# A change to a kernel

A Trainium2 kernel in raw Bass. Each change is traced through the code before it is run; then its result is given, and at the end why.

## The inputs

The reference program's inputs, by name, type and shape:

~~~text
x: float32 [8, 128, 512]
itok_B_3_7: int32 [8]
itok_Bx16_0_63: int32 [8, 16]
itok_B_207_1644: int32 [8]
L0_cond_A: float32 [8, 512, 16]
L0_cond_B: float32 [8, 16, 512]
L0_attn_weight_qkv: float32 [6144, 512]
L0_attn_weight_proj: float32 [512, 4096]
L0_cond2_Wq: float32 [4096, 512]
L0_cond2_Wk: float32 [1024, 512]
L0_cond2_Wv: float32 [1024, 512]
L0_cond2_Wo: float32 [512, 4096]
L0_cond2_q_norm_w: float32 [128]
L0_cond2_k_norm_w: float32 [128]
L0_cond2_k_cache: float32 [64, 32, 8, 128]
L0_cond2_v_cache: float32 [64, 32, 8, 128]
L0_ffn_W_base: float32 [512, 512]
L0_ffn_b_base: float32 [512]
L0_ffn_W_gate: float32 [8, 512]
L0_ffn_A: float32 [8, 16, 512]
L0_ffn_B: float32 [8, 512, 16]
~~~

## The kernel

This version passes the check below. Parts that the changes do not touch are left out, as marked.

~~~python
from contextlib import ExitStack
import numpy as np
import concourse.bass as bass
from concourse import mybir
F32 = mybir.dt.float32
F32R = mybir.dt.float32r
BF16 = mybir.dt.bfloat16
I32 = mybir.dt.int32
U32 = mybir.dt.uint32
ALU = mybir.AluOpType
ACT = mybir.ActivationFunctionType
AX = mybir.AxisListType
P = 128
N = 8
HID = 512
NC_ = HID // P
R = 16
G = 8
HG = 4
# ... lines 20 to 25 left out
E = 8
# ... lines 27 to 30 left out
QW = HG * P
PW = QW + 2 * P
TILES_W = 10
# ... lines 34 to 37 left out
def block_program(nc, x, ids_adapter, table_pages, cache_len, lora_a, lora_b, w_qkv, w_proj, wq, wk, wv, wo,
# ... lines 39 to 42 left out
    with ctx:
        def at(name, shape, dt, kb):
            return nc.alloc_sbuf_tensor_at(name, shape, dt, offset=base0 + int(kb * KB))
        def sem(name):
# ... lines 47 to 52 stand in the diff
        wpT_lo = at("wpT_lo", [P, HG, HID], F32R, 160)
        prod = at("prod", [P, 2, HG, P], F32, 28)
        xin = at("xin", [P, N, HID], F32, 32)
# ... lines 56 to 95 left out
        x2T_hi = at("x2T_hi", [P, NC_, N, P], F32R, 0)
        x2T_lo = at("x2T_lo", [P, NC_, N, P], F32R, 16)
        y = at("y", [P, N, HID], F32, 32)
        wo_hi = at("wo_hi", [P, 2, HG, HID], F32R, 48)
        wo_lo = at("wo_lo", [P, 2, HG, HID], F32R, 64)
# ... lines 101 to 105 left out
        qT_hi = at("qT_hi", [P, QW], F32R, 114)
        qT_lo = at("qT_lo", [P, QW], F32R, 116)
        rope_a = at("rope_a", [P, HG + 1, P], F32, 118)
# ... lines 109 to 111 left out
        wa_hi = at("wa_hi", [P, 2, NC_, PW], F32R, 136)
        wa_lo = at("wa_lo", [P, 2, NC_, PW], F32R, 160)
        wa_turn = at("wa_turn", [P, 2, NC_, PW], F32, 160)
        wo_turn = at("wo_turn", [P, 2, HG, HID], F32, 64)
# ... lines 116 to 142 left out
        before = at("before", [P, E, E], F32, 182)
        ident = at("ident", [P, P], F32, 205)
# ... lines 145 to 162 left out
        ps_a = ctx.enter_context(nc.psum_tensor("ps_a", [P, 2 * HID], F32))
        ps_b = ctx.enter_context(nc.psum_tensor("ps_b", [P, 2 * HID], F32))
        ps_t = [ctx.enter_context(nc.psum_tensor(f"ps_t{i}", [P, HID], F32)) for i in range(2)]
        ps_q = ctx.enter_context(nc.psum_tensor("ps_q", [P, HID], F32))
        ps_o = ctx.enter_context(nc.psum_tensor("ps_o", [P, HID], F32))
# ... lines 168 to 229 left out
        fo_lo = sem("fo_lo")
# ... lines 231 to 237 left out
        zt_lo = sem("zt_lo")
# ... lines 239 to 243 left out
        x2t_lo = sem("x2t_lo")
# ... lines 245 to 262 left out
        s_read = sem("s_read")
# ... lines 264 to 277 left out
        rq_done = sem("rq_done")
        kv_copied = sem("kv_copied")
        sqq_done = sem("sqq_done")
# ... lines 281 to 291 left out
        f_done = sem("f_done")
        lw_in = sem("lw_in")
# ... lines 294 to 300 stand in the diff
        yt_full = sem("yt_full")
        yt_done = sem("yt_done")
# ... lines 303 to 313 left out
        x2b = sem("x2b")
        eb_ok = sem("eb_ok")
# ... lines 316 to 322 stand in the diff
                w = [f"L{i}" for i in range(7) if i // 2 + 1 == n] + [f"Y{i}" for i in range(2) if N - 2 + i == n]
            nxt = not (last and n == N - 1)
# ... lines 325 to 329 left out
        def t_index(n, name, last):
            i = sum(len(groups_of(m, last)) for m in range(n)) + groups_of(n, last).index(name)
            return i, (PRO + i) % 2
        END = (G - 1) * PER_G + PRO + sum(len(groups_of(n, True)) for n in range(N))
        def yt_bank(n):
            return ps_t[(END + n) % 2]
        def base_bank(n):
            return (ps_q[:, :], ps_a[:, 0:HID], ps_a[:, HID:2 * HID])[n % 3]
        def hw_bank(n):
            return ps_b[:, (n % 2) * HID + 2 * P:(n % 2) * HID + 3 * P]
        LATE_DMAS = 3 + E
        TB_ANGLES = 16
# ... lines 342 to 348 stand in the diff
        def t_pos(i, name):
            return T_RING.index((i, name))
        def t_freed(i, name):
            kind, j = name[0], int(name[1])
            if kind == "W":
                return w_done, j + 1
            if kind == "V":
# ... lines 356 to 370 stand in the diff
            one = bass.ds(wpar, 1)
            if t < 6:
                return wa[:, one, :, t * P:(t + 1) * P].rearrange("p a c m -> p (a c) m")
            return wo_t[:, one, :, :].rearrange("p a h (j q b) -> p (a h) q j b", j=4, q=4)[:, :, t - 6, :, :]
        def hi_lo_target(name, g, kpar1, lo):
            if name == "q":
                return (qT_hi, qT_lo)[lo][:, :], HID
            if name[0] == "Y":
                return (x2T_hi, x2T_lo)[lo][:, :, int(name[1]), :], HID
# ... lines 380 to 393 left out
        def wait_alone(eng, s, value):
            eng.wait_ge(s, value)
            eng.sem_inc(waits_alone, 1)
        block = ctx.enter_context(nc.Block())
        @block.sync
        def _(sp):
            for n in range(0, N, 2):
                sp.dma_start(xin[:, n:n + 2, :], x[n:n + 2].rearrange("n b i -> b n i")).then_inc(x_in[n // 2], 16)
            def load_w(g):
                blocks = w_qkv[g * 6 * P:(g + 1) * 6 * P, :].rearrange("(k b) (c i a) -> i b c k a", b=32, c=NC_, i=4)
                for i in range(4):
                    sp.dma_start(wblk[32 * i:32 * i + 32, :, :, :], blocks[i]).then_inc(wq_in[g % 2], 16)
            def load_wp(g):
                sp.dma_start(wpraw[g % 2][:], w_proj[:, g * QW:(g + 1) * QW].rearrange("(t p) e -> p t e", p=P)
                             ).then_inc(wp_in[g % 2], 16)
            sp.dma_start(araw[:], lora_a.rearrange("a (p j) r -> p a (j r)", j=NC_)).then_inc(araw_in, 16)
            sp.dma_start(wraw[:], w_qkv[0:6 * P, :].rearrange("(t p) o -> p t o", p=P)).then_inc(wq_in[0], 16)
# ... lines 411 to 417 left out
            sp.wait_ge(w_done, 6)
            load_w(2)
# ... lines 420 to 426 stand in the diff
                    src = wk[bass.ds(g * P, P), :]
                elif t == HG + 1:
                    src = wv[bass.ds(g * P, P), :]
                else:
                    src = wo[(t - 6) * P:(t - 5) * P, bass.ds(g * QW, QW)]
                if t < 6:
# ... lines 433 to 441 stand in the diff
                             ).then_inc(kst_in[g % 2], 16)
            def stage_v(g, q):
                sp.dma_start(vst_d[g % 2][:, q, :, :],
                             v_cache[:, :, g, :].rearrange("a (f u q) d -> (a f) u q d", f=2, q=4)[:, :, q, :]
                             ).then_inc(vst_in[g % 2], 16)
            def scatter(g, h):
                sp.wait_ge(fo_lo, HG * g + h + 1)
# ... lines 449 to 453 left out
            for g in range(G):
# ... lines 455 to 465 left out
                if g == 2:
                    for n in range(N):
                        sp.wait_ge(mask_ok, n + 1)
# ... lines 469 to 485 stand in the diff
                    load_tables(1, 1)
            for s in range(N):
                sp.wait_ge(out2_done, N * (G - 1) + s + 1)
                sp.dma_start(x2_d[s], xin[:, s, :]).then_inc(x2_out[s % 2], 16)
            def step(g, n, last):
                J = g * N + n
                base = g * PER_G + PRO
                if g == 0 and n == 0:
                    wait_alone(sp, t_full, base)
                    load_wtile(g + 1, 0, 0)
                    load_wtile(g + 1, 1, 1)
                for t in tiles_of(n, last):
                    if t + 2 < TILES_W:
                        wait_alone(sp, wt_turned, g * TILES_W + t + 1)
                        load_wtile(g + 1, t + 2, t % 2)
                    elif g + 2 < G:
                        wait_alone(sp, wt_turned, g * TILES_W + t + 1)
                        load_wtile(g + 2, t + 2 - TILES_W, t % 2)
                if not last and n < 4:
# ... lines 505 to 508 left out
                    stage_k(g + 1, n)
                    stage_v(g + 1, n)
                if not (last and n >= N - 2):
                    wait_alone(sp, s_read, J * 4 + 4 + 2)
# ... lines 513 to 542 left out
        def _(pool):
            pool.memset(ident[:], 0.0).then_inc(ident_ok, 1)
# ... lines 545 to 640 left out
            def stats_q(J, par):
                wait_alone(pool, sqq_done, (J + 1) * HG + 1)
# ... lines 643 to 647 left out
                pool.tensor_scalar(qs[:, par, :], rs[:, par, 0:HG], -SCALE, None, ALU.mult).then_inc(st_done, 1)
            def k_low(J):
# ... lines 650 to 658 stand in the diff
                more = not (last and n >= N - 2)
                g2, n2 = (g, n + 2) if n < N - 2 else (g + 1, n + 2 - N)
# ... lines 661 to 670 left out
                pool.tensor_tensor(v_lo[:, 0:KC, :], vraw[:, par, :, :], v_hi[:, 0:KC, :].bitcast(F32),
                                   ALU.subtract).then_inc(vc_lo, 1)
                wait_alone(pool, vs_hi, J + 1)
                pool.tensor_tensor(v_lo[:, KC, :], kvown[:, 1, :], v_hi[:, KC, :].bitcast(F32), ALU.subtract
# ... lines 675 to 678 left out
                for t in tiles_of(n_of, g_of == G - 1)[:1] if g_of >= 0 else []:
                    wait_alone(pool, wt_hi, g_of * TILES_W + t + 1)
                    pool.tensor_tensor(w_dst(wa_lo, wo_lo, (g_of + 1) % 2, t),
                                       w_dst(wa_turn, wo_turn, (g_of + 1) % 2, t),
                                       w_dst(wa_hi, wo_hi, (g_of + 1) % 2, t).bitcast(F32),
                                       ALU.subtract).then_inc(wt_lo_pool, 1)
# ... lines 685 to 690 stand in the diff
                    stats_q(J + 1, 1 - par)
            for g in range(G - 1):
# ... lines 693 to 714 left out
        def _(pe):
            pe.wait_ge(ident_ok, 2)
            def x_transposes(n):
# ... lines 718 to 720 left out
                for c in range(NC_):
                    mm = pe.transpose(ps_t[n % 2][:, c * P:(c + 1) * P], xin[:, n, c * P:(c + 1) * P], ident[:])
                mm.then_inc(xt_full, 1)
            def lora_b_product(h):
                pe.wait_ge(xt_act, 4 * h + 4)
                for c in range(NC_):
                    mm = pe.matmul(ps_b[:, h * HID:(h + 1) * HID], bselT[:, c, :],
                                   xT[:, c, 4 * h:4 * h + 4, :].rearrange("p n b -> p (n b)"),
                                   start=(c == 0), stop=(c == NC_ - 1))
                mm.then_inc(zT_full, 1)
            def ring(i, name, srcs):
                pos = t_pos(i, name)
                if pos >= 2:
                    freed, count = t_freed(*T_RING[pos - 2])
                    pe.wait_ge(freed, count)
                for c, src in enumerate(srcs):
                    mm = pe.transpose(ps_t[pos % 2][:, c * P:(c + 1) * P], src, ident[:])
                return mm
            def w_group(t):
                if t == 0:
                    pe.wait_ge(wq_in[0], 16)
                ring(0, f"W{t}", [wraw[:, t, c * P:(c + 1) * P] for c in range(NC_)]).then_inc(w_full, 1)
            def v_group(t):
                if t == 0:
                    pe.wait_ge(wq_in[1], 16)
                ring(0, f"V{t}", [wraw1[:, t, c * P:(c + 1) * P] for c in range(NC_)]).then_inc(w_full, 1)
            def p_group(g, h):
                if h == 0:
                    pe.wait_ge(wp_in[g % 2], 16 * (g // 2 + 1))
                ring(g, f"P{h}", [wpraw[g % 2][:, ot, h * P:(h + 1) * P] for ot in range(NC_)]).then_inc(p_full, 1)
            def z_group(i, j):
# ... lines 752 to 761 stand in the diff
                elif g == 1:
                    pe.wait_ge(w_done, 6 + t + 1)
                elif t == 0:
                    pe.wait_ge(w_turned, 4 * (g - 1))
                if g >= 1 and t == 0:
                    pe.wait_ge(fo_lo, HG * (g - 1) + 3)
                if g >= 1 and t == 4:
                    pe.wait_ge(fo_lo, HG * g)
                for j in range(NC_):
                    mm = pe.matmul(ps_a[:, t * P:(t + 1) * P], wT[g % 2][:, j, t * P:(t + 1) * P], aall[:, j, :],
                                   start=(j == 0), stop=(j == NC_ - 1))
                if t == 5:
                    mm.then_inc(fold_full, 1)
            def mix_product(g):
# ... lines 776 to 779 left out
                for h in range(HG):
                    mm = pe.matmul(o[:, h * P:(h + 1) * P], folded[:, h, :], folded[:, 4, :], start=True, stop=True)
                mm.then_inc(mix_full, 1)
# ... lines 783 to 792 left out
            def fold_out(g, h):
                if h == 0:
                    pe.wait_ge(fvs_ok, g + 1)
                if h >= 2:
                    pe.wait_ge(fo_lo, HG * g + h - 1)
                pe.wait_ge(p_lo, HG * g + h + 1)
                mm3(pe, f_bank(h), fvs_hi[:, :], fvs_lo[:, :], wpT_hi[:, h, :], wpT_lo[:, h, :], True, True
                    ).then_inc(fo_full, 1)
            def z_out(i, s):
                g = i - 1
                k0, k1 = Z_FIRST[s], Z_FIRST[s] + s // 2
                if s == 0:
                    pe.wait_ge(fv_in[g % 2], 16 * 16 * (g // 2 + 1))
                pe.wait_ge(zt_lo, 5 * g + k1 // 4 + 1)
                if N * g + s >= 2:
                    pe.wait_ge(out2_done, N * g + s - 1)
                for k in range(k0, k1 + 1):
                    tp = k - k0
                    mm = mm3(pe, o_bank(s), zT_hi[:, k, :], zT_lo[:, k, :], fv[g % 2][:, tp, 0, :],
                             fv[g % 2][:, tp, 1, :], k == k0, k == k1)
# ... lines 813 to 822 stand in the diff
                    pe.transpose(ps_a[:, 0:P], ident[:], ident[:])
            chosen = choose[:, :, :].rearrange("p n r -> p (n r)")
            idle_products(24)
# ... lines 826 to 829 left out
            for c in range(NC_):
                mm = pe.matmul(ps_o[:, c * P:(c + 1) * P], ball[:, c * P:(c + 1) * P], chosen, start=True, stop=True)
            mm.then_inc(bt_full, 1)
# ... lines 833 to 839 left out
            for j in range(NC_):
                mm = pe.transpose(ps_q[:, j * P:(j + 1) * P], araw_j[:, j, :, :].rearrange("p a r -> p (a r)"), ident[:])
            mm.then_inc(at_full, 1)
            lora_b_product(1)
            pe.wait_ge(at_done, 1)
            for c in range(NC_):
                mm = pe.matmul(ps_a[:, c * P:(c + 1) * P], aT[:, 32 * c:32 * c + 32, :].rearrange("q p j -> q (p j)"),
                               chosen, start=True, stop=True)
            mm.then_inc(as_full, 1)
# ... lines 849 to 851 left out
            for n in range(N):
                mm = pe.matmul(ps_o[:, n * R:(n + 1) * R], zlT[:, n, :], ident[:, n * R:(n + 1) * R],
                               start=True, stop=True)
            mm.then_inc(zl_full, 1)
# ... lines 856 to 885 left out
            for i in range(1, G):
# ... lines 887 to 913 left out
                z_out(i, 4)
# ... lines 915 to 919 left out
                z_out(i, 5)
# ... lines 921 to 923 left out
                z_out(i, 6)
                z_out(i, 7)
            def transposed(idx, bank, outs_ins):
                pe.wait_ge(t_lo, idx + 1)
                for o, i in outs_ins:
                    mm = pe.transpose(ps_t[bank][:, o * P:(o + 1) * P], i, ident[:])
                return mm.then_inc(t_full, 1)
            def project_q(n, wpar, cs):
                for c in cs:
                    wh, wl = (w[:, bass.ds(wpar, 1), c, 0:QW].rearrange("p a m -> p (a m)") for w in (wa_hi, wa_lo))
# ... lines 934 to 954 stand in the diff
            z_group(G, 2)
            x2_transposes(0)
            z_out(G, 2)
            z_group(G, 3)
# ... lines 959 to 985 stand in the diff
                pe.transpose(ps_k, rope_a[:, HG, :], ident[:]).then_inc(kt_full, 1)
            def values(cs, own_group, last_head_group):
                for c in cs:
# ... lines 989 to 992 left out
                    mm = mm3(pe, ps_o[:, :], v_hi[:, c, :], v_lo[:, c, :], pT_hi[:, c, :], pT_lo[:, c, :],
                             c == 0, c == KC)
                if cs[-1] == KC:
                    mm.then_inc(pv_full, 1)
            def out_proj(wpar, heads):
                for h in heads:
                    wh, wl = (w[:, bass.ds(wpar, 1), h, :].rearrange("p a m -> p (a m)") for w in (wo_hi, wo_lo))
                    mm = mm3(pe, ps_o[:, :], oT_hi[:, h, :], oT_lo[:, h, :], wh, wl, h == 0, h == HG - 1)
                if heads[-1] == HG - 1:
                    mm.then_inc(f_full, 1)
            own_k(0)
            def late_group(i, bank, t):
# ... lines 1005 to 1010 left out
                elif t == 5:
                    pe.wait_ge(t_lo, i + 1)
                    for c in range(NC_):
                        mm = pe.transpose(ps_t[bank][:, c * P:c * P + E], gateraw[:, c:HID:NC_],
                                          ident[0:E, 0:E])
                    mm.then_inc(t_full, 1)
# ... lines 1017 to 1019 left out
            def step(g, n, first, last):
# ... lines 1021 to 1024 left out
                first = first and n == 0
# ... lines 1026 to 1033 left out
                def scores(h, halves=(0, 1)):
                    s, q = ps_s[h % 2], slice(h * P, (h + 1) * P)
                    if 0 in halves:
                        pe.wait_ge(s_read, J * 4 + h + 1)
# ... lines 1038 to 1041 left out
                    if 1 in halves:
                        if h == 0:
                            pe.wait_ge(kt_lo, J + 1)
                        mm3(pe, s[:, HID:HID + HALF], qT_hi[:, q], qT_lo[:, q], kT_hi[:, par, HALF:KEYS],
# ... lines 1046 to 1049 left out
                pe.wait_ge(t_lo, start + (2 if first else 0))
# ... lines 1051 to 1061 left out
                if not first:
                    pe.wait_ge(f_done, J)
# ... lines 1064 to 1069 stand in the diff
                    if n == N - 1:
                        pe.wait_ge(wt_lo_pool, g * N + 6)
                    project_q(n1, wpar1, [0, 1])
                probs_group(0)
                scores(2)
                if nxt:
                    project_q(n1, wpar1, [2, 3])
                probs_group(1)
                scores(3)
                if not nxt:
                    pe.wait_ge(sqq_done, G * N * HG + 1)
                    base_product(0)
                    pe.wait_ge(s_read, G * N * HG + 2)
                    gate(0)
                if not first:
# ... lines 1085 to 1087 left out
                    project_kv(n1, wpar1)
                probs_group(2)
# ... lines 1090 to 1095 stand in the diff
                    out_proj(wpar0, [0])
                if nxt:
                    pe.wait_ge(rq_done, J + 2)
                    transposed(*idx("q"), [(h, rope_a[:, h, :]) for h in range(HG)])
                if not first:
# ... lines 1101 to 1103 left out
                if not first:
                    out_proj(wpar0, [3])
                if nxt:
                    pe.wait_ge(s_read, J * 4 + 4 + 2)
                    own_k(J + 1)
                transposed(*idx("DS"), [(h, sm[:, h, CACHED:KEYS]) for h in range(HG)])
            def y_transposes(n):
# ... lines 1111 to 1115 left out
                for c in range(NC_):
                    mm = pe.transpose(yt_bank(n)[:, c * P:(c + 1) * P], y[:, n, c * P:(c + 1) * P], ident[:])
                mm.then_inc(yt_full, 1)
            def yt_ready(n):
                if n < 2:
                    pe.wait_ge(t_lo, (G - 1) * PER_G + PRO + sum(len(groups_of(m, True)) for m in range(N - 2 + n)) + 1
# ... lines 1122 to 1124 left out
            def gate(n):
# ... lines 1126 to 1128 left out
                for c in range(NC_):
                    mm = mm3(pe, ps_b[:, (n % 2) * HID:(n % 2) * HID + P + E], x2T_hi[:, c, n, :],
                             x2T_lo[:, c, n, :], gaT_hi[:, c, :], gaT_lo[:, c, :], c == 0, c == NC_ - 1)
                mm.then_inc(g_full, 1)
            def base_product(n):
# ... lines 1134 to 1136 left out
                for c in range(NC_):
                    mm = mm3(pe, base_bank(n), x2T_hi[:, c, n, :],
# ... lines 1139 to 1184 left out
        def _(act):
# ... lines 1186 to 1191 left out
            for n in range(N):
                act.wait_ge(xt_full, n + 1)
                act.activation(xT[:, :, n, :], ps_t[n % 2][:, :].rearrange("p (c b) -> p c b", c=NC_), ACT.Copy
                               ).then_inc(xt_act, 1)
            def ring(i, name):
                return ps_t[t_pos(i, name) % 2]
            def w_copy(t):
                act.wait_ge(w_full, t + 1)
                act.activation(wT[0][:, :, t * P:(t + 1) * P], ring(0, f"W{t}")[:, :].rearrange("p (c b) -> p c b", c=NC_),
                               ACT.Copy).then_inc(w_done, 1)
            def v_copy(t):
                act.wait_ge(w_full, 6 + t + 1)
                act.activation(wT[1][:, :, t * P:(t + 1) * P], ring(0, f"V{t}")[:, :].rearrange("p (c b) -> p c b", c=NC_),
                               ACT.Copy).then_inc(w_done, 1)
            def p_copy(g, h):
                act.wait_ge(p_full, HG * g + h + 1)
                act.activation(wpT_hi[:, h, :], ring(g, f"P{h}")[:, :], ACT.Copy).then_inc(p_hi, 1)
            def z_copy(i, j):
                act.wait_ge(zt_full, 5 * (i - 1) + j + 1)
                if i == 1 and j == 0:
# ... lines 1212 to 1221 stand in the diff
                               ).then_inc(fold_done, 1)
                act.activation(fvs_hi[:, :], ps_a[:, 5 * P:6 * P], ACT.Copy).then_inc(fvs_hi_ok, 1)
            def mix_copy(g):
                act.wait_ge(mix_full, g + 1)
                act.activation(mix[:, :, :].rearrange("p h m -> p (h m)"), s_bank(9 * g)[:, :], ACT.Copy
                               ).then_inc(mix_done, 1)
            def out_copy(g, h):
# ... lines 1229 to 1231 left out
                act.activation(st[:, h, 0, :], f_bank(h), ACT.Copy).then_inc(fo_hi, 1)
            def soft_exp(g):
                act.wait_ge(smx, 4 * g + 2)
                sc = soft[:, :, :, :].rearrange("p s h t -> p (s h t)")
# ... lines 1236 to 1242 stand in the diff
            fold_copy(0)
            p_copy(0, 0)
# ... lines 1245 to 1262 left out
            for i in range(1, G):
# ... lines 1264 to 1279 left out
                z_copy(i, 3)
                out_copy(i, 2)
# ... lines 1282 to 1297 stand in the diff
                if len(dst.shape) == 3:
                    src = src.rearrange("p (c m) -> p c m", c=dst.shape[1])
                if len(dst.shape) == 4:
                    src = src.rearrange("p (h b j) -> p h j b", h=HG, j=4)
                act.activation(dst, src, ACT.Copy).then_inc(t_hi, 1)
            def copy_kv(J):
                act.wait_ge(akv_full, J + 1)
                act.activation(kvown[:, :, :].rearrange("p a d -> p (a d)"), ps_o[:, 0:2 * P], ACT.Copy
                               ).then_inc(kv_copied, 1)
            def square_k(J, par):
                act.wait_ge(kv_copied, J + 1)
                act.activation(rope_b[:, HG, :], kvown[:, 0, :], ACT.Square, accum_out=ss[:, par, HG:HG + 1]
                               ).then_inc(sq_done, 1)
            def own_k_hi(J, par):
                act.wait_ge(kt_full, J + 1)
                act.activation(kT_hi[:, par, CACHED:KEYS], ps_k, ACT.Copy).then_inc(kt_hi, 1)
            def squares_q(J, par, heads=range(HG)):
                for h in heads:
                    if h == 0:
                        act.wait_ge(ro_ab, (J + 1) * 3)
                    act.wait_ge(sqq_done, J * HG + h + 1)
                    act.activation(squares[:], ps_q[:, h * P:(h + 1) * P], ACT.Square, accum_out=ss[:, par, h:h + 1]
                                   ).then_inc(sqq_done, 1)
            def copy_k(J):
                act.wait_ge(k_turned, J + 1)
                act.activation(kT_hi[:, J % 2, 0:CACHED], kT_turn[:, J % 2, 0:CACHED], ACT.Copy).then_inc(k_hi, 1)
# ... lines 1324 to 1343 stand in the diff
            def turned_hi(g, t):
                act.wait_ge(wt_turned, g * TILES_W + t + 1)
                act.activation(w_dst(wa_hi, wo_hi, (g + 1) % 2, t),
                               w_dst(wa_turn, wo_turn, (g + 1) % 2, t), ACT.Copy).then_inc(wt_hi, 1)
            def late_copy(idx, bank, i):
                act.wait_ge(t_full, idx + 1)
                if i < 6:
                    dst, src = late_parts(bank, i, 0)
                else:
                    dst = ebT[:, :].rearrange("p (o j) -> p j o", j=NC_)
                    src = ps_t[bank][:, :].rearrange("p (j o) -> p j o", j=NC_)
                act.activation(dst, src, ACT.Copy).then_inc(t_hi, 1)
            def step(g, n, first, last):
                first = first and n == 0
                J = g * N + n
                base = g * PER_G + PRO
# ... lines 1360 to 1362 left out
                def group(name):
# ... lines 1364 to 1367 left out
                    dst, width = hi_lo_target(name, g, kpar1, 0)
                    copy_hi(base + i, bank, dst, width)
                def exponentials(h):
                    act.wait_ge(s_read, J * 4 + h + 1 + 2)
                    act.activation(sm[:, h, :], sm[:, h, :], ACT.Exp, bias=mn[:, h:h + 1], scale=-1.0,
                                   accum_out=den[:, h:h + 1]).then_inc(e_done, 1)
                def own_v_hi():
                    act.wait_ge(kv_copied, J + 1)
                    act.wait_ge(pv_full, J + 1)
                    act.activation(v_hi[:, KC, :], kvown[:, 1, :], ACT.Copy).then_inc(vs_hi, 1)
                def normalise(h):
                    act.wait_ge(r_done, J * 4 + h + 1)
                    act.activation(sm[:, h, :], sm[:, h, :], ACT.Copy, scale=rd[:, h:h + 1]).then_inc(p_act, 1)
# ... lines 1381 to 1433 left out
            def hw_copy(n):
# ... lines 1435 to 1437 left out
                act.activation(hwT[:, n % 2, :], hw_bank(n), ACT.Copy).then_inc(ht_done, 1)
# ... lines 1439 to 1456 left out
        def _(dve):
# ... lines 1458 to 1483 left out
            def bounded():
# ... lines 1485 to 1487 left out
                for dst in (sin_t, cos_t):
                    dve.tensor_scalar(dst[:], dst[:], 3.1415925, -3.1415925, ALU.min, ALU.max).then_inc(tb, 1)
# ... lines 1490 to 1511 left out
            dve.tensor_copy(bselT[:, :, :].rearrange("p c m -> p (c m)"), ps_o[:, :]).then_inc(bt_done, 1)
# ... lines 1513 to 1515 left out
            dve.tensor_copy(aT[:, :, :], ps_q[:, :].rearrange("q (j p) -> q p j", j=NC_)).then_inc(at_done, 1)
# ... lines 1517 to 1524 left out
            dve.tensor_copy(zl[:, :, :].rearrange("p n r -> p (n r)"), ps_o[:, 0:P]).then_inc(zl_done, 1)
            dve.wait_ge(smx0, 1)
            def ring(i, name):
                return ps_t[t_pos(i, name) % 2]
# ... lines 1529 to 1545 left out
            def soft_max(g):
# ... lines 1547 to 1552 left out
                dve.tensor_tensor(soft_rows(), sc, rmax[:, :].unsqueeze(2).broadcast_to([P, N * HG, N]), ALU.subtract
# ... lines 1554 to 1566 left out
            def p_low(g, h):
                dve.wait_ge(p_hi, HG * g + h + 1)
                dve.tensor_tensor(wpT_lo[:, h, :], ring(g, f"P{h}")[:, :], wpT_hi[:, h, :].bitcast(F32), ALU.subtract
                                  ).then_inc(p_lo, 1)
            def z_low(i, j):
                if i == 1 and j == 3:
                    dve.wait_ge(tab_ok, 8)
                dve.wait_ge(zt_hi, 5 * (i - 1) + j + 1)
# ... lines 1575 to 1585 stand in the diff
                                  ).then_inc(fvs_ok, 1)
            def out_low(g, h):
# ... lines 1588 to 1590 left out
                dve.tensor_tensor(st[:, h, 1, :], f_bank(h), st[:, h, 0, :].bitcast(F32), ALU.subtract
                                  ).then_inc(fo_lo, 1)
            def x2_sum(i, s):
                g = i - 1
                dve.wait_ge(out2_full, N * g + s + 1)
                if g >= 1:
                    dve.wait_ge(out2_done, N * (g - 1) + s + 1)
# ... lines 1598 to 1604 stand in the diff
            p_low(0, 1)
            p_low(0, 2)
# ... lines 1607 to 1629 left out
            for i in range(1, G):
# ... lines 1631 to 1652 left out
                x2_sum(i, 3)
# ... lines 1654 to 1659 left out
                x2_sum(i, 4)
# ... lines 1661 to 1667 left out
                x2_sum(i, 5)
# ... lines 1669 to 1672 left out
                sums_s(i, 7)
                soft_max(i)
# ... lines 1675 to 1688 stand in the diff
            x2_sum(G, 3)
            x2_low(1)
            z_low(G, 4)
            dve.wait_ge(zt_lo, 5 * G)
            dve.sem_inc(t_lo, 2)
            dve.sem_inc(f_done, 1)
            def copy_lo(idx, bank, hi, lo, width=HID):
                dve.wait_ge(t_hi, idx + 1)
                src = ps_t[bank][:, 0:width]
                if len(hi.shape) == 3:
                    src = src.rearrange("p (c m) -> p c m", c=hi.shape[1])
                if len(hi.shape) == 4:
                    src = src.rearrange("p (h b j) -> p h j b", h=HG, j=4)
                dve.tensor_tensor(lo, src, hi.bitcast(F32), ALU.subtract).then_inc(t_lo, 1)
            def rope_q_parts(J, par):
                q = ps_q[:, :].rearrange("p (h d) -> p h d", h=HG)
# ... lines 1705 to 1707 left out
                dve.tensor_tensor(rope_a[:, 0:HG, :], q, ta, ALU.mult).then_inc(ro_ab, 1)
                rope_q_half(par, 0)
            def rope_q_half(par, half):
                q = ps_q[:, :].rearrange("p (h d) -> p h d", h=HG)
# ... lines 1712 to 1715 left out
            def rope_q(J):
                dve.wait_ge(ro_ab, (J + 1) * 3)
                dve.tensor_tensor(rope_a[:, 0:HG, :], rope_a[:, 0:HG, :], rope_b[:, 0:HG, :], ALU.add
                                  ).then_inc(rq_done, 1)
            def own_k_lo(J, par):
                dve.wait_ge(kt_hi, J + 1)
                dve.tensor_tensor(kT_lo[:, par, CACHED:KEYS], ps_k, kT_hi[:, par, CACHED:KEYS].bitcast(F32),
                                  ALU.subtract).then_inc(kt_lo, 1)
            def rope_k(J, par):
# ... lines 1725 to 1727 left out
                dve.scalar_tensor_tensor(out=rope_a[:, HG, :], in0=k, scalar=r, in1=tab[:, par, 2, :],
# ... lines 1729 to 1735 left out
                dve.tensor_tensor(rope_a[:, HG, :], rope_a[:, HG, :], rope_b[:, HG, :], ALU.add).then_inc(rk_done, 1)
            tab_g = [0, 0]
# ... lines 1738 to 1772 stand in the diff
                                  oT_hi[:, :, :].rearrange("p h m -> p (h m)").bitcast(F32), ALU.subtract
                                  ).then_inc(o_lo, 1)
            def add_output(count, m, new=False):
# ... lines 1776 to 1779 left out
                if new:
                    dve.tensor_copy(y[:, m, :], ps_o[:, :]).then_inc(f_done, 1)
                else:
                    dve.tensor_tensor(y[:, m, :], ps_o[:, :], y[:, m, :], ALU.add).then_inc(f_done, 1)
            def step(g, n, first, last):
                J = g * N + n
                base = g * PER_G + PRO
# ... lines 1787 to 1791 left out
                def turn(t):
                    dve.wait_ge(wt_in[t % 2], (g * (TILES_W // 2) + t // 2 + 1) * 64)
                    raw = wtile[:, t % 2, :]
                    if t < 6:
                        raw = raw.rearrange("p (c m) -> p c m", c=NC_)
                    else:
                        raw = raw.rearrange("p (j c a) -> p c j a", j=4, c=NC_)
                    dve.transpose(w_dst(wa_turn, wo_turn, (g + 1) % 2, t), raw).then_inc(wt_turned, 1)
                def group(name):
                    i, bank = t_index(n, name, last)
                    if name[0] == "L":
                        dve.wait_ge(t_hi, base + i + 1)
                        if name == "L6":
                            dve.sem_inc(t_lo, 1)
                        else:
                            lo, src = late_parts(bank, int(name[1:]), 1)
                            hi, _ = late_parts(bank, int(name[1:]), 0)
                            dve.tensor_tensor(lo, src, hi.bitcast(F32), ALU.subtract).then_inc(t_lo, 1)
# ... lines 1810 to 1813 left out
                def least(h):
# ... lines 1815 to 1819 left out
                    dve.tensor_tensor_reduce(out=sm[:, h, :].rearrange("p (b k) -> p b k", b=2), in0=halves,
                                             in1=mask[:, par, :].rearrange("p (b k) -> p b k", b=2),
                                             scale=qs[:, par, h:h + 1], scalar=3.0e38, op0=ALU.add, op1=ALU.min,
                                             accum_out=mn[:, h:h + 1]).then_inc(s_read, 1)
# ... lines 1824 to 1871 left out
                if len(tiles) > 1:
                    t = tiles[1]
                    dve.wait_ge(wt_hi, g * TILES_W + t + 1)
# ... lines 1875 to 1984 left out
~~~

## The check

Each version is built for the chip and then run in the instruction-level simulator with its race detector on. The run must end, and the outputs must be finite and agree with the reference within bounds. A version can fail by a data race, a semaphore race, a deadlock, NaN or inf, wrong values, a read of memory that it has not written, or a refusal by the build. The simulator fills memory that was never written with NaN and refuses most reads of bytes that still belong to an earlier tile.

## Change 1, to the kernel above

~~~diff
--- before.py
+++ after.py
@@ -47,6 +47,8 @@
             return ctx.enter_context(nc.semaphore(name))
         wraw = at("wraw", [P, 6, HID], F32, 148)
         wblk = at("wblk", [P, NC_, 24, 32], F32, 148)
+        w0blk = at("w0blk", [P, 6, HID], F32, 148)
+        wo0blk = at("wo0blk", [P, HG, HID], F32, 172)
         wraw1 = at("wraw1", [P, 6, HID], F32, 184)
         wpraw = [at("wpraw0", [P, HG, HID], F32, 172), at("wpraw1", [P, HG, HID], F32, 12)]
         wpT_hi = at("wpT_hi", [P, HG, HID], F32R, 20)
@@ -294,7 +296,8 @@
         bias_in = sem("bias_in")
         yt_hi = sem("yt_hi")
         w0_in = sem("w0_in")
-        w0_full = sem("w0_full")
+        wo0_in = sem("wo0_in")
+        w0_turned = sem("w0_turned")
         w0_hi = sem("w0_hi")
         w0_lo = sem("w0_lo")
         x2r_in = [sem(f"x2r_in{i}") for i in range(2)]
@@ -316,7 +319,7 @@
         waits_alone = sem("waits_alone")
         W_FIRST = {0: 0, 1: 1, 2: 2, 3: 3, 4: 4, 5: 5, 6: 6, 7: 8}
         W_COUNT = {0: 1, 1: 1, 2: 1, 3: 1, 4: 1, 5: 1, 6: 2, 7: 2}
-        PRO = HG + 1
+        PRO = 1
         def groups_of(n, last):
             w = []
             if last:
@@ -342,7 +345,7 @@
         T_FIRST = ["W0", "W1", "W2", "W3", "W4", "W5", "P0", "P1", "V0", "V1", "P2", "V2", "P3", "V3", "V4", "V5"]
         T_BOTH = ["Z0", "Z1", "P0", "P1", "Z2", "P2", "P3", "Z3", "Z4"]
         T_SECOND = ["P0", "P1", "Z0", "Z1", "Z2", "P2", "P3", "Z3", "Z4"]
-        T_LAST = ["C0", "C1", "C2", "C3", "C4", "Z0", "C5", "Z1", "Z2", "Z3", "Z4"]
+        T_LAST = ["Z0", "Z1", "Z2", "Z3", "Z4"]
         T_RING = ([(0, m) for m in T_FIRST] + [(1, m) for m in T_SECOND] +
                   [(i, m) for i in range(2, G) for m in T_BOTH] +
                   [(G, m) for m in T_LAST])
@@ -356,15 +359,15 @@
                 return w_done, 6 + j + 1
             if kind == "P":
                 return p_lo, HG * i + j + 1
-            if kind == "Z":
-                return zt_lo, 5 * (i - 1) + j + 1
-            return w0_lo, j + 1
+            return zt_lo, 5 * (i - 1) + j + 1
         Z_FIRST = [sum(m // 2 + 1 for m in range(s)) for s in range(N)]
         Z_OF = [s for s in range(N) for _ in range(s // 2 + 1)]
         def s_bank(pos):
             return ps_o if pos % 2 == 0 else ps_q
         def f_bank(h):
             return ps_a[:, (h % 2) * HID:(h % 2 + 1) * HID]
+        def x2_bank(s):
+            return f_bank(s) if s < 6 else (ps_o, ps_q)[s - 6][:, :]
         def o_bank(s):
             return ps_b[:, (s % 2) * HID:(s % 2 + 1) * HID]
         def w_dst(wa, wo_t, wpar, t):
@@ -420,7 +423,7 @@
             def load_tables(n, par):
                 sp.dma_start(tab[:, par, :, :].rearrange("p a d -> p (a d)"), tab_d[n]).then_inc(tab_in[par], 16)
                 sp.dma_start(mask[:, par, 0:CACHED], mask_d[n]).then_inc(tab_in[par], 16)
-            def load_wtile(g, t, slot):
+            def tile_blocks(g, t):
                 if t < HG:
                     src = wq[bass.ds(g * QW + t * P, P), :]
                 elif t == HG:
@@ -433,9 +436,18 @@
                     blocks = src.rearrange("(j b) (c i a) -> i b c j a", j=4, c=NC_, i=4)
                 else:
                     blocks = src.rearrange("(b j) (c i a) -> i b j c a", j=4, c=NC_, i=4)
+                return blocks
+            def load_wtile(g, t, slot):
+                blocks = tile_blocks(g, t)
                 for i in range(4):
                     sp.dma_start(wtile[32 * i:32 * i + 32, slot, :].rearrange("b (u v a) -> b u v a", u=4, v=4),
                                  blocks[i]).then_inc(wt_in[slot], 16)
+            def load_w0(t):
+                blocks = tile_blocks(0, t)
+                dst, arrived = (w0blk[:, t, :], w0_in) if t < 6 else (wo0blk[:, t - 6, :], wo0_in)
+                for i in range(4):
+                    sp.dma_start(dst[32 * i:32 * i + 32, :].rearrange("b (u v a) -> b u v a", u=4, v=4),
+                                 blocks[i]).then_inc(arrived, 16)
             def stage_k(g, c):
                 sp.dma_start(kst_d[g % 2][:, c, :, :],
                              k_cache[:, :, g, c * 32:(c + 1) * 32].rearrange("a (f j) e -> (a f) j e", f=2)
@@ -469,17 +481,11 @@
                         sp.dma_start(mask_d[n], maskall[:, n, :]).then_inc(tab_out, 16)
                 if g == G - 2:
                     sp.wait_ge(w_turned, 4 * (G - 2))
-                    sp.dma_start(wraw[:, 0:HG, :], wq[0:QW, :].rearrange("(t p) i -> p t i", p=P)
-                                 ).then_inc(w0_in, 16)
-                    sp.dma_start(wraw[:, HG, :], wk[0:P, :]).then_inc(w0_in, 16)
-                    sp.dma_start(wraw[:, HG + 1, :], wv[0:P, :]).then_inc(w0_in, 16)
-                    sp.dma_start(wpraw[0][:], wo[:, 0:QW].rearrange("(t p) e -> p t e", p=P)).then_inc(w0_in, 16)
-                if g == 4:
-                    for i in range(4):
-                        stage_k(0, i)
-                if g == 5:
-                    for i in range(4):
-                        stage_v(0, i)
+                    for t in range(6):
+                        load_w0(t)
+                if g == G - 1:
+                    for t in range(6, TILES_W):
+                        load_w0(t)
                 if g == 4:
                     sp.wait_ge(tab_out, 32 * N)
                     load_tables(0, 0)
@@ -650,9 +656,17 @@
                 wait_alone(pool, k_hi, J + 1)
                 pool.tensor_tensor(kT_lo[:, J % 2, 0:CACHED], kT_turn[:, J % 2, 0:CACHED],
                                    kT_hi[:, J % 2, 0:CACHED].bitcast(F32), ALU.subtract).then_inc(k_lo, 1)
+            def w0_low(t):
+                pool.wait_ge(w0_hi, t + 1)
+                pool.tensor_tensor(w_dst(wa_lo, wo_lo, 0, t), w_dst(wa_turn, wo_turn, 0, t),
+                                   w_dst(wa_hi, wo_hi, 0, t).bitcast(F32), ALU.subtract).then_inc(w0_lo, 1)
+            for t in range(6):
+                w0_low(t)
             stats_k(0, 0)
             stats_q(0, 0)
             k_low(0)
+            w0_low(6)
+            w0_low(7)
             def step(g, n, last):
                 J = g * N + n
                 par = n % 2
@@ -685,6 +699,9 @@
                 if more:
                     wait_alone(pool, vc_lo, J + 1)
                     gather_v(g2, n2)
+                if J == 0:
+                    w0_low(8)
+                    w0_low(9)
                 if not (last and n == N - 1):
                     stats_k(J + 1, 1 - par)
                 if not (last and n == N - 1):
@@ -752,10 +769,6 @@
                 g = i - 1
                 pe.wait_ge(z_done, N * g + Z_OF[4 * j + 3] + 1)
                 ring(i, f"Z{j}", [z[:, 4 * j + c, :] for c in range(4)]).then_inc(zt_full, 1)
-            def c_group(t):
-                if t == 0:
-                    pe.wait_ge(w0_in, 64)
-                ring(G, f"C{t}", [wraw[:, t, c * P:(c + 1) * P] for c in range(NC_)]).then_inc(w0_full, 1)
             def fold(g, t):
                 if g == 0:
                     pe.wait_ge(w_done, t + 1)
@@ -813,10 +826,15 @@
                 mm.then_inc(out2_full, 1)
             def x2_transposes(s):
                 pe.wait_ge(out2_done, N * (G - 1) + s + 1)
-                if s >= 2:
+                if 2 <= s < 6:
                     pe.wait_ge(x2t_lo, s - 1)
+                if s == 6:
+                    pe.wait_ge(kv_copied, 1)
+                if s == 7:
+                    pe.wait_ge(rq_done, 1)
+                    pe.wait_ge(sqq_done, HG + 1)
                 for c in range(NC_):
-                    mm = pe.transpose(f_bank(s)[:, c * P:(c + 1) * P], xin[:, s, c * P:(c + 1) * P], ident[:])
+                    mm = pe.transpose(x2_bank(s)[:, c * P:(c + 1) * P], xin[:, s, c * P:(c + 1) * P], ident[:])
                 mm.then_inc(x2t_full, 1)
             def idle_products(count):
                 for _ in range(count):
@@ -934,21 +952,15 @@
                     mm = mm3(pe, ps_q[:, :], x2T_hi[:, c, n, :], x2T_lo[:, c, n, :], wh, wl, c == 0, c == NC_ - 1)
                 if cs[-1] == NC_ - 1:
                     mm.then_inc(aq_full, 1)
-            def w0_tail(t):
-                transposed(t, t % 2, [(c, wpraw[0][:, t, c * P:(c + 1) * P]) for c in range(NC_)])
             def project_kv(n, wpar):
                 for c in range(NC_):
                     wh, wl = (w[:, bass.ds(wpar, 1), c, QW:PW].rearrange("p a m -> p (a m)") for w in (wa_hi, wa_lo))
                     mm = mm3(pe, ps_o[:, 0:2 * P], x2T_hi[:, c, n, :], x2T_lo[:, c, n, :], wh, wl,
                              c == 0, c == NC_ - 1)
                 mm.then_inc(akv_full, 1)
-            c_group(0)
-            c_group(1)
-            c_group(2)
-            c_group(3)
-            c_group(4)
+            pe.wait_ge(fo_lo, HG * G - 1)
+            idle_products(12)
             z_group(G, 0)
-            c_group(5)
             z_group(G, 1)
             z_out(G, 0)
             z_out(G, 1)
@@ -959,27 +971,23 @@
             z_out(G, 3)
             x2_transposes(1)
             z_group(G, 4)
+            z_out(G, 4)
+            x2_transposes(2)
+            z_out(G, 5)
+            x2_transposes(3)
             pe.wait_ge(y_done, N * G)
             pe.wait_ge(w0_lo, 6)
             pe.wait_ge(x2t_lo, 1)
+            project_q(0, 0, range(NC_))
             project_kv(0, 0)
-            project_q(0, 0, range(NC_))
-            z_out(G, 4)
-            w0_tail(0)
-            x2_transposes(2)
-            z_out(G, 5)
-            w0_tail(1)
-            x2_transposes(3)
             z_out(G, 6)
-            w0_tail(2)
             x2_transposes(4)
-            w0_tail(3)
             z_out(G, 7)
             pe.sem_inc(pv_full, 1)
             x2_transposes(5)
+            pe.wait_ge(rq_done, 1)
+            transposed(0, 0, [(h, rope_a[:, h, :]) for h in range(HG)])
             x2_transposes(6)
-            pe.wait_ge(rq_done, 1)
-            transposed(HG, HG % 2, [(h, rope_a[:, h, :]) for h in range(HG)])
             x2_transposes(7)
             def own_k(J):
                 pe.wait_ge(rk_done, J + 1)
@@ -1064,6 +1072,8 @@
                     pe.wait_ge(vc_lo, J)
                     pe.wait_ge(vs_lo, J)
                     values(range(KC + 1), start - 1, start - 2)
+                if first:
+                    pe.wait_ge(x2t_lo, N)
                 if nxt:
                     pe.wait_ge(rq_done, J + 1)
                     pe.wait_ge(sqq_done, (J + 1) * HG + 1)
@@ -1090,6 +1100,8 @@
                 if not first:
                     if nxt:
                         pe.wait_ge(kv_copied, J + 2)
+                    if g == 0 and n == 1:
+                        pe.wait_ge(w0_lo, TILES_W)
                     if g >= 1 and n == 1:
                         pe.wait_ge(wt_lo_pool, g * N)
                         pe.wait_ge(wt_lo_dve, g * 2)
@@ -1212,10 +1224,9 @@
                     act.wait_ge(sin_ok, 2)
                 act.activation(zT_hi[:, 4 * j:4 * j + 4, :].rearrange("p k m -> p (k m)"), ring(i, f"Z{j}")[:, :],
                                ACT.Copy).then_inc(zt_hi, 1)
-            def c_copy(t):
-                act.wait_ge(w0_full, t + 1)
-                act.activation(w_dst(wa_hi, wo_hi, 0, t),
-                               ring(G, f"C{t}")[:, :].rearrange("p (c m) -> p c m", c=NC_), ACT.Copy).then_inc(w0_hi, 1)
+            def w0_copy(t):
+                act.wait_ge(w0_turned, t + 1)
+                act.activation(w_dst(wa_hi, wo_hi, 0, t), w_dst(wa_turn, wo_turn, 0, t), ACT.Copy).then_inc(w0_hi, 1)
             def fold_copy(g):
                 act.wait_ge(fold_full, g + 1)
                 act.activation(folded[:, :, :].rearrange("p a m -> p (a m)"), ps_a[:, 0:5 * P], ACT.Copy
@@ -1236,7 +1247,7 @@
                 act.activation(sc, sc, ACT.Exp, scale=SCALE).then_inc(exp2, 1)
             def x2_hi(s):
                 act.wait_ge(x2t_full, s + 1)
-                act.activation(x2T_hi[:, :, s, :], f_bank(s).rearrange("p (c b) -> p c b", c=NC_), ACT.Copy
+                act.activation(x2T_hi[:, :, s, :], x2_bank(s).rearrange("p (c b) -> p c b", c=NC_), ACT.Copy
                                ).then_inc(x2t_hi, 1)
             for t in range(6):
                 w_copy(t)
@@ -1282,16 +1293,21 @@
                 out_copy(i, 3)
                 z_copy(i, 4)
                 soft_exp(i)
-            for t in range(5):
-                c_copy(t)
+            w0_copy(0)
+            w0_copy(1)
             z_copy(G, 0)
-            c_copy(5)
+            w0_copy(2)
             z_copy(G, 1)
+            w0_copy(3)
+            w0_copy(4)
             z_copy(G, 2)
+            w0_copy(5)
             x2_hi(0)
             z_copy(G, 3)
             x2_hi(1)
             z_copy(G, 4)
+            x2_hi(2)
+            x2_hi(3)
             def copy_hi(idx, bank, dst, width=HID):
                 act.wait_ge(t_full, idx + 1)
                 src = ps_t[bank][:, 0:width]
@@ -1324,20 +1340,18 @@
             act.sem_inc(sqq_done, 1)
             copy_kv(0)
             square_k(0, 0)
-            copy_hi(0, 0, w_dst(wa_hi, wo_hi, 0, 6))
-            x2_hi(2)
             squares_q(0, 0)
-            copy_hi(1, 1, w_dst(wa_hi, wo_hi, 0, 7))
-            x2_hi(3)
-            copy_hi(2, 0, w_dst(wa_hi, wo_hi, 0, 8))
+            copy_k(0)
+            w0_copy(6)
             x2_hi(4)
-            copy_hi(3, 1, w_dst(wa_hi, wo_hi, 0, 9))
+            w0_copy(7)
             x2_hi(5)
-            copy_k(0)
+            copy_hi(0, 0, qT_hi[:, :])
             x2_hi(6)
-            copy_hi(HG, HG % 2, qT_hi[:, :])
+            own_k_hi(0, 0)
             x2_hi(7)
-            own_k_hi(0, 0)
+            w0_copy(8)
+            w0_copy(9)
             def output_hi(count):
                 act.wait_ge(pv_full, count + 1)
                 act.activation(oT_hi[:, :, :].rearrange("p h m -> p (h m)"), ps_o[:, :], ACT.Copy).then_inc(o_hi, 1)
@@ -1575,11 +1589,14 @@
                 hi = zT_hi[:, 4 * j:4 * j + 4, :].rearrange("p k m -> p (k m)")
                 dve.tensor_tensor(zT_lo[:, 4 * j:4 * j + 4, :].rearrange("p k m -> p (k m)"), ring(i, f"Z{j}")[:, :],
                                   hi.bitcast(F32), ALU.subtract).then_inc(zt_lo, 1)
-            def c_low(t):
-                dve.wait_ge(w0_hi, t + 1)
-                dve.tensor_tensor(w_dst(wa_lo, wo_lo, 0, t),
-                                  ring(G, f"C{t}")[:, :].rearrange("p (c m) -> p c m", c=NC_),
-                                  w_dst(wa_hi, wo_hi, 0, t).bitcast(F32), ALU.subtract).then_inc(w0_lo, 1)
+            def w0_turn(t):
+                if t == 0:
+                    dve.wait_ge(w0_in, 6 * 64)
+                if t == 6:
+                    dve.wait_ge(wo0_in, HG * 64)
+                raw = (w0blk[:, t, :].rearrange("p (c m) -> p c m", c=NC_) if t < 6 else
+                       wo0blk[:, t - 6, :].rearrange("p (j c a) -> p c j a", j=4, c=NC_))
+                dve.transpose(w_dst(wa_turn, wo_turn, 0, t), raw).then_inc(w0_turned, 1)
             def fold_low(g):
                 dve.wait_ge(fvs_hi_ok, g + 1)
                 dve.tensor_tensor(fvs_lo[:, :], ps_a[:, 5 * P:6 * P], fvs_hi[:, :].bitcast(F32), ALU.subtract
@@ -1598,7 +1615,7 @@
                 dve.tensor_tensor(xin[:, s, :], o_bank(s), xin[:, s, :], ALU.add).then_inc(out2_done, 1)
             def x2_low(s):
                 dve.wait_ge(x2t_hi, s + 1)
-                dve.tensor_tensor(x2T_lo[:, :, s, :], f_bank(s).rearrange("p (c b) -> p c b", c=NC_),
+                dve.tensor_tensor(x2T_lo[:, :, s, :], x2_bank(s).rearrange("p (c b) -> p c b", c=NC_),
                                   x2T_hi[:, :, s, :].bitcast(F32), ALU.subtract).then_inc(x2t_lo, 1)
             fold_low(0)
             p_low(0, 0)
@@ -1675,14 +1692,17 @@
                 x2_sum(i, 6)
                 soft_sum(i)
                 x2_sum(i, 7)
-            for t in range(5):
-                c_low(t)
+            w0_turn(0)
+            w0_turn(1)
+            w0_turn(2)
             z_low(G, 0)
-            c_low(5)
+            w0_turn(3)
             z_low(G, 1)
+            w0_turn(4)
             x2_sum(G, 0)
             x2_sum(G, 1)
             z_low(G, 2)
+            w0_turn(5)
             x2_low(0)
             x2_sum(G, 2)
             z_low(G, 3)
@@ -1738,35 +1758,33 @@
             def tab_count(J, par):
                 g, n = tab_g
                 return (g * 4 + n // 2 + 1) * 32
-            def w0_tail(t):
-                copy_lo(t, t % 2, w_dst(wa_hi, wo_hi, 0, 6 + t), w_dst(wa_lo, wo_lo, 0, 6 + t))
             def turn_k(J):
                 g, n = J // N, J % N
                 dve.wait_ge(kg_in[n % 2], (g * 4 + n // 2 + 1) * 16)
                 dve.transpose(kT_turn[:, n % 2, 0:CACHED], kblk[:, n % 2, :]).then_inc(k_turned, 1)
+            x2_sum(G, 4)
+            x2_low(2)
+            x2_sum(G, 5)
+            x2_low(3)
             rope_q_parts(0, 0)
             rope_q_half(0, 1)
             turn_k(0)
-            x2_sum(G, 4)
-            w0_tail(0)
-            x2_low(2)
             rope_q(0)
+            w0_turn(6)
+            x2_sum(G, 6)
             rope_k(0, 0)
-            x2_sum(G, 5)
-            w0_tail(1)
-            x2_low(3)
-            x2_sum(G, 6)
-            w0_tail(2)
+            w0_turn(7)
             x2_low(4)
-            w0_tail(3)
             x2_sum(G, 7)
+            w0_turn(8)
             x2_low(5)
+            dve.wait_ge(x2t_lo, 6)
+            dve.sem_inc(s_read, 2)
+            copy_lo(0, 0, qT_hi[:, :], qT_lo[:, :])
             x2_low(6)
-            copy_lo(HG, HG % 2, qT_hi[:, :], qT_lo[:, :])
+            own_k_lo(0, 0)
             x2_low(7)
-            dve.wait_ge(x2t_lo, N)
-            dve.sem_inc(s_read, 2)
-            own_k_lo(0, 0)
+            w0_turn(9)
             def output_lo(count):
                 dve.wait_ge(o_hi, count)
                 dve.tensor_tensor(oT_lo[:, :, :].rearrange("p h m -> p (h m)"), ps_o[:, :],
~~~

### Trace

1. The diff hunk by hunk:
   - `w0blk` is added at 148 KB and `wo0blk` at 172 KB.
   - `w0_full` goes; `wo0_in` and `w0_turned` come.
   - `PRO` goes from 5 to 1.
   - `T_LAST` loses C0 to C5, and `t_freed` loses that branch.
   - `x2_bank` sends slots 6 and 7 to `ps_o` and `ps_q`.
   - On sync, `tile_blocks` is split out of `load_wtile`, and `load_w0` is added.
   - In the sync g loop, the old first-weight loads are replaced. The blocks with `stage_k(0, i)` and `stage_v(0, i)` are removed.
   - Pool gets `w0_low(0..9)`.
   - PE loses `c_group` and `w0_tail`, runs the q projection before kv, and gets new waits in `x2_transposes` and `step`.
   - ACT gets `w0_copy`, and DVE gets `w0_turn`; both have reordered prologues.

2. SBUF placement. `w0blk` is 6*512*4 = 12288 bytes, so 148 to 160 KB. `wa_hi` is 2*4*768*4 = 24 KB from 136, so its parity 1 half is exactly 148 to 160. `w0_copy` writes parity 0, 136 to 148. `wo0blk` is 8 KB, 172 to 180, inside the parity 1 half of `wa_turn` (172 to 184). The first parity 1 write there is `turn(0)` in `step(0, 0)`, on DVE behind `w0_turn(9)` and behind DVE's own wait on `r_done`, which a `reciprocal` issued after `w0_turn(9)` raises. Parity 1 of `wa_hi` is written by `turned_hi`, which waits on `wt_turned`, raised by DVE instructions issued after those reads. These overlaps have an order.

3. Does `w0_turn(0)` hit `wpT_lo`? `wpT_lo` is 160 to 168 KB and parity 0 of `wa_turn` is 160 to 172. The last readers are `fold_out(7, h)`. DVE's `out_low(7, h)` subtracts `st[:, h, 0, :]`, which `out_copy` writes from the fold bank. PE additionally waits `fo_lo, HG * G - 1`. The position of `out_low(7, 3)` on DVE is left out, though ACT shows `out_copy(i, 3)` within the i loop. No fault is visible.

4. Load counts. `load_w0(t)` issues four DMAs of 16. Six tiles make 6*64 = 384 on `w0_in`, and `w0_turn(0)` waits for `6 * 64`. Four wo tiles make 256 on `wo0_in`, met by `HG * 64`. Both are waits for a full total, so the Trainium skill's warning about partial DMA counts does not bite. `blocks[i]` destinations use dim 0 for partitions only. The new transpose is fp32 SBUF to SBUF on 32-wide blocks, the same form as `turn`.

5. Ring and group numbers. With `PRO = 1`, `transposed(0, 0, ...)` needs `t_lo >= 1`; DVE gives 2 by `sem_inc(t_lo, 2)`. ACT `copy_hi(0, 0, ...)` waits `t_full >= 1`, then DVE `copy_lo(0, ...)` brings `t_lo` to 3. `step(0, 0)` on PE waits `start + 2` with start = base = 1, that is 3. Counts agree. `T_LAST` now holds Z0 to Z4, all issued by `z_group(G, j)`.

6. x2 banks. Slot 2 waits `x2t_lo >= 1`, slot 5 waits 4. Slot 6 goes to `ps_o` after `kv_copied >= 1`. Slot 7 goes to `ps_q` after `rq_done >= 1` and `sqq_done >= 5`: ACT adds 1 and then four squares, giving 5. PE waits `x2t_lo >= N` before the next projection. These close.

7. Weight splitting across engines. PE waits `w0_lo >= 6`: pool `w0_low(0..5)` wait `w0_hi` 1 to 6, ACT `w0_copy(0..5)` wait `w0_turned` 1 to 6, and DVE `w0_turn(0..5)` precede `x2_low(0)`. No cycle is visible, provided pool gets there. `w0_low(8)` and `w0_low(9)` sit in `step` J = 0 after `gather_v`; ACT issues `w0_copy(8)` and `w0_copy(9)` before its steps. PE waits `w0_lo >= 10` at g = 0, n = 1, before `out_proj`.

8. The removed staging. `stage_k(g, c)` writes `kst_d[g % 2][:, c, ...]` from `k_cache` head group g and raises `kst_in[g % 2]` by 16; `stage_v` does the same with `vst_in`. Before the change, group 0 was staged by `if g == 4` and `if g == 5`, four pieces each. After the change, does anything stage group 0? The remaining printed callers are `stage_k(g + 1, n)` and `stage_v(g + 1, n)` under `if not last and n < 4`. At attention g = 0 they stage group 1, at g = 1 group 2, and so on to group 7. Group 0 has no caller. No other hunk adds one, and the header offsets leave no room for an unshown change: the g loop hunk goes -469/+481, exactly the 12 lines added before it.

9. Who depends on it? DVE `turn_k(0)` has g = 0, n = 0 and waits `kg_in[0] >= 16`, raised by the K gather on pool. The gathers read the staged tensors. Their waits on `kst_in` and `vst_in` are in left-out lines, but these semaphores exist for exactly that, and the baseline's parity 0 total for group 0 was 4*16 = 64. Now `kst_in[0]` stays 0 until `stage_k(2, n)` in sync's `step(1, n)`.

10. Can `step(1, n)` on sync be reached first? Sync `step(0, 0)` does `wait_alone(sp, t_full, base)` with base 1, then `wait_alone(sp, wt_turned, 1)`, raised by DVE `turn` in its `step(0, ...)`. DVE reaches that only after `turn_k(0)`, which needs the gather, which needs the staged group 0. The later waits `s_read, J * 4 + 6` also need attention progress. So the stage of group 2 is behind the gather that would consume its increments, and the cycle closes: pool waits for `kst_in[0]`, DVE for `kg_in[0]`, ACT at `copy_k(0)` for `k_turned`, PE at `own_k(0)` for `rk_done`, sync for `wt_turned`.

11. Correction to step 7: if the first gather is issued on pool before `w0_low(0)`, pool stops there, so `w0_lo` stays 0 and PE stops even earlier, at `pe.wait_ge(w0_lo, 6)`. The outcome is the same kind.

12. Alternative. Were the gather not waiting on the stage, it would read never-written DRAM in `kst_d[0]` and give a bad read or NaN. The presence of a per-parity stage semaphore speaks for the wait. The rest of the change (banks, counts, placement) closes on printed lines. The lost `stage_k(0, i)` and `stage_v(0, i)` hold on every schedule, so the forecast is a hang at the first K gather of group 0. The remaining doubt lies in left-out lines that could stage group 0 elsewhere.

Verdict before the run: it deadlocks (chance of passing: 8 in 100).

### Result

The version deadlocked.

~~~text
DeadlockException: Deadlock detected!
simulate(): machine quiescent with 16 timeline(s) still parked — deadlock:
  core 0 I-1468: parked on SemWait { wait: SyncWait { sync_type: semaphore, id: 181, ant_name: Some("kst_in0"), wait_mode: sem_ge_imm, wait_value: Some(64), wait_reg: None }, receive_overhead_ns: 8 }
  core 0 I-15016: parked on SemWait { wait: SyncWait { sync_type: semaphore, id: 163, ant_name: Some("zt_full"), wait_mode: sem_ge_imm, wait_value: Some(31), wait_reg: None }, receive_overhead_ns: 8 }
  core 0 I-19055: parked on SemWait { wait: SyncWait { sync_type: semaphore, id: 164, ant_name: Some("zt_hi"), wait_mode: sem_ge_imm, wait_value: Some(31), wait_reg: None }, receive_overhead_ns: 7 }
[cut]
~~~

## Trying a fix

Step 8 found it: I-1468 waits for `kst_in0` at 64, the four group 0 K pieces. The 31 on `zt_full` and `zt_hi` is `5 * 6 + 1`, the i = 7 loop, so it parks earlier than step 10 assumed. Restoring both stagings at their old places suffices.

~~~diff
--- before.py
+++ after.py
@@ -487,4 +487,10 @@
                     for t in range(6, TILES_W):
                         load_w0(t)
+                if g == 4:
+                    for i in range(4):
+                        stage_k(0, i)
+                if g == 5:
+                    for i in range(4):
+                        stage_v(0, i)
                 if g == 4:
                     sp.wait_ge(tab_out, 32 * N)
~~~

Four K pieces at g == 4 and four V pieces at g == 5 raise `kst_in[0]` and `vst_in[0]` by 64 each, at the same points of the sync loop as in the passing kernel, before the first-weight loads of g == 6. No space is added. The hang hid the new first-weight path; its printed counts and bank waits close, so the remaining doubt is a fault touching left-out lines. Chance of passing: 88 in 100.

The patched version passed the check.

The run confirms that with both stagings back the program ends and its outputs pass; it was not run on a chip. The patch cures the fault: the staged data and the increments return. It gives up only the deletion of the two blocks. No run restored the K half or the V half alone, so the need for `stage_v(0, i)` rests on the printed callers; the wait of its reader is in left-out lines.

## Why change 1 failed

The deciding rule comes from the code and the message: a `wait_ge` needs increments that some reachable instruction makes. Before the change, the `if g == 4` and `if g == 5` blocks on sync made them ahead of all attention steps, whose own staging begins at `g + 1`. A chip would hang too, since the Trainium skill on debugging hangs names unsatisfiable semaphore waits as a cause.

The trace in hindsight. The forecast of the trace was right. Step 8 decided it by listing the callers of `stage_k`.

Step 10 is false in "ACT at `copy_k(0)` for `k_turned`" and "DVE for `kg_in[0]`": by the counts in the message they stand at `z_copy(7, 0)` and `z_low(7, 0)`, before the attention prologue. "PE at `own_k(0)`" falls with them, since `z_group(7, 0)` had not completed. "Sync for `wt_turned`" is false too: before its steps sync waits for `out2_done` to reach `N * (G - 1) + s + 1`, at least 57. Only DVE's `x2_sum(G, s)`, which comes after `z_low(7, 0)`, can bring it there.

Step 11 is false in "PE stops even earlier, at `pe.wait_ge(w0_lo, 6)`": `z_group(7, 0)` comes earlier still. What ties `z_group(7, 0)` to the parked wait on `kst_in0` is in left-out lines.

Step 5 took `start` as base, and step 9 took the gather's wait, from left-out lines. The result shows a wait at 64 and speaks against step 12's alternative of a gather without a wait. The passing run of the patched version bears out the bank and count checks in the simulator only.

To carry over. When a change removes an instruction that raises a semaphore, list every remaining one that raises it. Check that each waited total (here 4*16 = 64) can still be reached by increments that do not themselves depend on that wait being passed. If the removed instruction also moved data, check that something else still writes those bytes before they are read.
